# A change to a kernel

A Trainium2 kernel in raw Bass. Each change is traced through the code before it is run; then its result is given, and at the end why.

## The inputs

From the reference program:

~~~python
kernel_name = 'mk_hybrid_d2_jaxref_r8_95c5ce'
~~~

The reference program's inputs, by name, type and shape:

~~~text
L0_attn_a_h: float32 [16, 256, 128]
L0_attn_a_w_qc: float32 [128, 32]
L0_attn_a_w_qup: float32 [32, 512]
L0_attn_a_w_k: float32 [128, 64]
L0_attn_a_w_v: float32 [128, 64]
L0_attn_a_g_qnorm: float32 [64]
L0_attn_a_g_knorm: float32 [64]
L0_attn_a_w_gate: float32 [64, 3]
L0_attn_a_b_gate: float32 [3]
L0_attn_a_sink_logit: float32 [8]
L0_attn_a_w_out_group: float32 [2, 256, 64]
L0_attn_a_w_out: float32 [128, 128]
L0_attn_b_Wq: float32 [128, 128]
L0_attn_b_bq: float32 [128]
L0_attn_b_Wk: float32 [128, 128]
L0_attn_b_bk: float32 [128]
L0_attn_b_Wv: float32 [128, 128]
L0_attn_b_bv: float32 [128]
L0_attn_b_Wo: float32 [128, 128]
L0_attn_b_bo: float32 [128]
L0_ffn_gate_w: float32 [8, 128]
L0_ffn_w1: float32 [8, 512, 128]
L0_ffn_w2: float32 [8, 128, 512]
L0_ffn_w3: float32 [8, 512, 128]
L1_attn_a_Wq: float32 [64, 1024]
L1_attn_a_Wk: float32 [64, 256]
L1_attn_a_Wv: float32 [64, 256]
L1_attn_a_Wo: float32 [1024, 128]
L1_attn_a_q_phase_angle: float32 [16]
L1_attn_a_alibi_log_slopes: float32 [16]
L1_attn_b_ln1_w: float32 [4, 128]
L1_attn_b_ln1_b: float32 [4, 128]
L1_attn_b_attn_w: float32 [4, 128, 384]
L1_attn_b_attn_b: float32 [4, 384]
L1_attn_b_aproj_w: float32 [4, 128, 128]
L1_attn_b_aproj_b: float32 [4, 128]
L1_attn_b_ln2_w: float32 [4, 128]
L1_attn_b_ln2_b: float32 [4, 128]
L1_attn_b_fc_w: float32 [4, 128, 512]
L1_attn_b_fc_b: float32 [4, 512]
L1_attn_b_mproj_w: float32 [4, 512, 128]
L1_attn_b_mproj_b: float32 [4, 128]
L1_ffn_w_gate: int32 [384, 128]
L1_ffn_w_up: int32 [384, 128]
L1_ffn_w_down: int32 [128, 384]
~~~

## The kernel

This version passes the check below. Parts that the changes do not touch are left out, as marked.

~~~python
import math
from contextlib import ExitStack
import numpy as np
import concourse.bass as bass
from concourse import mybir
ALU = mybir.AluOpType
ACT = mybir.ActivationFunctionType
AX_X = mybir.AxisListType.X
F32 = mybir.dt.float32
I32 = mybir.dt.int32
U32 = mybir.dt.uint32
P = 128
# ... lines 13 to 20 left out
ST = SEQ // P
# ... lines 22 to 29 left out
        self.sem, self.per = sem, per
    def start(self, eng):
        eng.sem_inc(self.sem, 2 * self.per)
    def at(self, chunk, n):
        return (chunk + 2) * self.per + n
# ... lines 35 to 70 left out
class Norm:
    def __init__(self, nc, ctx, name, x, ident, tiles, ps=None, bank_free=None, gain=None, shift=None):
        CT = self.tiles = tiles
        CW = CT * P
        def sb(n, shape):
            return ctx.enter_context(nc.sbuf_tensor(f"{name}_{n}", shape, F32))
# ... lines 77 to 87 left out
        self.ps = ctx.enter_context(nc.psum_tensor(f"{name}_psT", [P, CW], F32)) if ps is None else ps[:, 0:CW]
# ... lines 89 to 108 left out
    def on_vector(self, dve, c):
        CT = self.tiles
        for t in range(CT):
            dve.bn_stats(self.stats[:, t, :], self.x[:, c * CT + t, :]).then_inc(self.stat_done.sem, 1)
        dve.wait_ge(self.pow_done.sem, self.pow_done.at(c - 1, 1))
        dve.wait_ge(self.xn_done.sem, self.xn_done.at(c - 1, CT))
        dve.wait_ge(self.stat_done.sem, self.stat_done.at(c, CT))
        dve.sem_inc(self.turns, 1)
        for t in range(CT):
            dve.bn_aggr(self.mv[:, t, :], self.stats[:, t, :]).then_inc(self.mv_done.sem, 1)
# ... lines 119 to 152 left out
def feed_forward(nc, name, x, ident, w1, w3, w2, blocks):
    with Phase() as ctx:
        def sb(n, shape):
            return ctx.enter_context(nc.sbuf_tensor(f"{name}_{n}", shape, F32))
        def ps(n, shape):
            return ctx.enter_context(nc.psum_tensor(f"{name}_{n}", shape, F32))
# ... lines 159 to 234 left out
        def _(dve):
# ... lines 236 to 246 left out
            for c in range(2):
                norm.on_vector(dve, c)
# ... lines 249 to 251 left out
            def body(c, u):
                norm.on_vector(dve, c + 2)
# ... lines 254 to 281 left out
def routed_experts(nc, name, x, ident, w1, w3, w2, gate_w, consts, slots_in, slots_out, slot, share, scattered):
    E, EH, EB, G, GROUPS, SLOT_TILES = M0.E, M0.EH, M0.EB, M0.G, M0.GROUPS, M0.SLOT_TILES
    order, upper, ones, tile_at = consts
    with Phase() as ctx:
        def sb(n, shape, dt=F32):
            return ctx.enter_context(nc.sbuf_tensor(f"{name}_{n}", shape, dt))
        def ps(n, shape):
            return ctx.enter_context(nc.psum_tensor(f"{name}_{n}", shape, F32))
        def sem(n):
            return ctx.semaphore(nc, f"{name}_{n}")
# ... lines 292 to 306 left out
        with nc.Block() as block:
# ... lines 308 to 330 left out
            def _(dve):
# ... lines 332 to 334 left out
                def front(c, u):
                    dve.wait_ge(kept.sem, kept.at(c - 1, 2))
                    dve.sem_inc(norm.turns, 1)
                    norm.on_vector(dve, c)
# ... lines 339 to 623 left out
        at = c * ST + t
# ... lines 625 to 644 left out
def mixed_attention(nc, x, ident, w, on_sync):
    H, HD, NB, X, C = A0.H, A0.HD, A0.NB, A0.X, A0.C
    HP = H // 2
    with Phase() as ctx:
        def sb(n, shape):
            return ctx.enter_context(nc.sbuf_tensor(f"mix_{n}", shape, F32))
        def ps(n, shape):
            return ctx.enter_context(nc.psum_tensor(f"mix_{n}", shape, F32))
        def sem(n):
            return ctx.semaphore(nc, f"mix_{n}")
# ... lines 655 to 722 left out
        turned = signal("turned", 6 * ST)
# ... lines 724 to 787 left out
        def _(pool):
            norm.start(nc, pool=pool)
            turned.start(pool)
            def project(c, u):
                for t in range(ST):
                    pool.wait_ge(prepared.sem, prepared.at(c, t + 1))
                    pool.sem_inc(norm.turns, 1)
                    pool.tensor_scalar(ms[:, t, :], ss[:, t, :], 1.0 / HD, 1e-6, ALU.mult,
                                       ALU.add).then_inc(turned.sem, 1)
                    pool.wait_ge(turned.sem, turned.at(c, 2 * t + 1))
                    pool.tensor_tensor(rms[:, t, :], ms[:, t, :], half[:, t, :], ALU.pow).then_inc(turned.sem, 1)
                for t in range(ST):
# ... lines 800 to 802 left out
                    for n, to in enumerate((rc, rs)):
                        pool.tensor_tensor(to[:], head, rope[:, t, n:n + 1, :].to_broadcast([P, H + 1, 32]),
                                           ALU.mult).then_inc(turned.sem, 1)
                    pool.wait_ge(turned.sem, turned.at(c, k + 2))
                    pool.tensor_tensor(qk[:, t, :, 0:16], rc[:, :, 0:16], rs[:, :, 16:32],
                                       ALU.subtract).then_inc(turned.sem, 1)
                    pool.tensor_tensor(qk[:, t, :, 16:32], rc[:, :, 16:32], rs[:, :, 0:16],
                                       ALU.add).then_inc(turned.sem, 1)
                    pool.wait_ge(turned.sem, turned.at(c, k + 4))
# ... lines 812 to 819 left out
        def _(pe):
# ... lines 821 to 847 left out
            def turn_queries(c, t):
                pe.wait_ge(turned.sem, turned.at(c, 2 * ST + 4 * (t + 1)))
# ... lines 850 to 1023 left out
        def _(dve):
# ... lines 1025 to 1031 left out
            def scale_rows(c):
                for t in range(ST):
                    dve.wait_ge(turned.sem, turned.at(c, 2 * t + 2))
# ... lines 1035 to 1037 left out
            def gain_keys(c):
                for t in range(ST):
                    dve.wait_ge(turned.sem, turned.at(c, 2 * ST + 4 * (t + 1)))
# ... lines 1041 to 1120 left out
            def beside(sc, st, c, u, t, fc, ft):
# ... lines 1122 to 1124 left out
                for h in range(H):
# ... lines 1126 to 1137 left out
                    if t == 1 and h == 1:
                        norm.on_vector(dve, c + 2)
# ... lines 1140 to 1146 left out
            norm.on_vector(dve, 0)
# ... lines 1148 to 1153 left out
            norm.on_vector(dve, 1)
# ... lines 1155 to 1164 left out
def single_attention(nc, x, ident, w, results):
    HD = D
    with Phase() as ctx:
        def sb(n, shape):
            return ctx.enter_context(nc.sbuf_tensor(f"one_{n}", shape, F32))
        def ps(n, shape):
            return ctx.enter_context(nc.psum_tensor(f"one_{n}", shape, F32))
        def sem(n):
            return ctx.semaphore(nc, f"one_{n}")
# ... lines 1174 to 1309 left out
        def _(dve):
# ... lines 1311 to 1314 left out
            def statistics(c, u):
# ... lines 1316 to 1318 left out
                norm.on_vector(dve, c)
# ... lines 1320 to 1370 left out
def grouped_attention(nc, x, ident, w, results):
    H, HD, KVH, HP, IN, REP, OH = G1.H, G1.HD, G1.KVH, G1.HP, G1.IN, G1.REP, G1.OH
    F = 3 + HP // 2
    with Phase() as ctx:
        def sb(n, shape):
            return ctx.enter_context(nc.sbuf_tensor(f"grp_{n}", shape, F32))
        def ps(n, shape):
            return ctx.enter_context(nc.psum_tensor(f"grp_{n}", shape, F32))
        def sem(n):
            return ctx.semaphore(nc, f"grp_{n}")
# ... lines 1381 to 1584 left out
        def _(act):
# ... lines 1586 to 1594 left out
            def turned(c, t, h):
                n = t * H + h
                act.wait_ge(e_tr.sem, e_tr.at(c, n + 1))
                act.wait_ge(o_mm.sem, o_mm.at(c, n - 1))
                act.activation(eT[:, n % 2, 0:t + 1, :],
                               ps_t[n % 2][:, 0:keys(t)].rearrange("p (b q) -> p b q", b=t + 1),
                               ACT.Copy).then_inc(e_ev.sem, 1)
            def normal(c, u):
                norm.on_scalar(act, c, u, (front_mm.sem, front_mm.at(c - 2, F)))
            def beside(sc, st, c, u, t):
                for h in range(H):
                    turned(c, t, h)
# ... lines 1607 to 1617 left out
        def _(dve):
# ... lines 1619 to 1657 left out
            def beside(sc, st, c, u, t):
                for h in range(H):
# ... lines 1660 to 1664 left out
                    if t == 0 and h == 2:
                        combine.settle(dve, c + 1)
                        norm.on_vector(dve, c + 1)
# ... lines 1668 to 1686 left out
            norm.on_vector(dve, 0)
# ... lines 1688 to 1701 left out
def spectral_layers(nc, rows_x, ident, w):
    HD, WRAP, HB = H1.HD, H1.WRAP, H1.HB
    with Phase() as ctx:
        def sb(n, shape):
            return ctx.enter_context(nc.sbuf_tensor(f"spec_{n}", shape, F32))
        def ps(n, shape):
            return ctx.enter_context(nc.psum_tensor(f"spec_{n}", shape, F32))
        def sem(n):
            return ctx.semaphore(nc, f"spec_{n}")
# ... lines 1711 to 1749 left out
        norm_a = Norm(nc, ctx, "spec_a", x, ident, ST, ps=ps_n, gain=ln[:, 0:1], shift=ln[:, 1:2])
        norm_c = Norm(nc, ctx, "spec_c", x, ident, ST, ps=ps_n, gain=ln[:, 2:3], shift=ln[:, 3:4])
        norm_a.bank_free = lambda c: (norm_c.xT_done.sem, norm_c.xT_done.at(max(c - 3, -2) if isinstance(c, int)
                                                                            else c - 3, 1))
        norm_c.bank_free = lambda c: (norm_a.xT_done.sem, norm_a.xT_done.at(c + 2, 1))
# ... lines 1755 to 1757 left out
        d_ev = signal("d_ev", ST)
# ... lines 1759 to 1761 left out
        cosined = signal("cosined", 2)
# ... lines 1763 to 1810 left out
        with nc.Fori(0, H1.LAYERS) as layer:
# ... lines 1812 to 1830 left out
            with nc.Block() as block:
                @block.gpsimd
                def _(pool):
                    norm_a.start(nc, pool=pool)
# ... lines 1835 to 1837 left out
                    def differences(c, u):
                        pool.wait_ge(norm_a.xT_done.sem, norm_a.xT_done.at(c, 1))
                        pool.wait_ge(d_mm.sem, d_mm.at(c - 2, ST))
                        pool.tensor_tensor(dT[:, u, 1:SEQ], norm_a.xT[:, u, 1:SEQ], norm_a.xT[:, u, 0:SEQ - 1],
                                           ALU.subtract).then_inc(diffed.sem, 1)
                    def multiply(c, u):
                        pool.wait_ge(cosined.sem, cosined.at(c, 2))
# ... lines 1845 to 1847 left out
                                               ALU.mult).then_inc(crossed.sem, 1)
                    def multiplied(c):
                        pool.wait_ge(crossed.sem, crossed.at(c, 4))
                        pool.tensor_tensor(cross[:, 0, :, :], cross[:, 0, :, :], cross[:, 1, :, :],
                                           ALU.add).then_inc(crossed.sem, 1)
                        pool.tensor_tensor(cross[:, 2, :, :], cross[:, 2, :, :], cross[:, 3, :, :],
                                           ALU.subtract).then_inc(crossed.sem, 1)
                        pool.wait_ge(crossed.sem, crossed.at(c, 6))
                        pool.wait_ge(hamilton.sem, hamilton.at(c - 1, HAM))
                        pool.tensor_tensor(comp[:, 3, :, :], cross[:, 0, :, :], cross[:, 2, :, :],
                                           ALU.subtract).then_inc(crossed.sem, 1)
                    for c in range(2):
                        norm_a.on_pool(pool, c)
                        differences(c, c)
                    norm_a.on_pool(pool, 2)
                    multiply(0, 0)
                    multiplied(0)
                    def body(c, u):
                        multiply(c + 1, 1 - u)
                        differences(c + 2, u)
                        multiplied(c + 1)
                        norm_c.on_pool(pool, c)
                        norm_a.on_pool(pool, c + 3)
                    pairs(pool, body)
                @block.tensor
                def _(pe):
                    norm_a.start(nc, pe=pe)
                    norm_c.start(nc, pe=pe)
                    for s in (x_mm, d_mm, w_mm, z_mm, y_mm, m_mm, h_mm):
                        s.start(pe)
                    def project(c, u, t):
                        pe.wait_ge(norm_a.xT_done.sem, norm_a.xT_done.at(c, 1))
                        pe.wait_ge(x_ev.sem, x_ev.at(c, t))
                        pe.matmul(ps_x[:], norm_a.xT[:, u, t * P:(t + 1) * P], qkv_w[:], start=True,
                                  stop=True).then_inc(x_mm.sem, 1)
                    def project_differences(c, u):
                        pe.wait_ge(diffed.sem, diffed.at(c, 1))
                        for t in range(ST):
                            pe.wait_ge(d_ev.sem, d_ev.at(c, t))
                            pe.matmul(ps_d[:], dT[:, u, t * P:(t + 1) * P], qkv_w[:, :, HD:WRAP], start=True,
                                      stop=True).then_inc(d_mm.sem, 1)
                    def turn(c):
                        pe.wait_ge(hamilton.sem, hamilton.at(c, HAM))
                        pe.wait_ge(w_ev.sem, w_ev.at(c - 1, 1))
                        for t in range(ST):
                            last = pe.transpose(ps_w[:, t * P:(t + 1) * P], product[:, t, :], ident[:])
                        last.then_inc(w_mm.sem, 1)
                    def to_frequencies(c):
                        pe.wait_ge(w_ev.sem, w_ev.at(c, 1))
                        pe.wait_ge(filtered.sem, filtered.at(c - 1, 1))
                        pe.matmul(ps_z[:], hartley[:], wT[:], start=True, stop=True).then_inc(z_mm.sem, 1)
                    def bias(b):
                        pe.matmul(ps_y[:], one[0:1, :], b[0:1, :].unsqueeze(1).to_broadcast([1, ST, D]),
                                  start=True, stop=False, skip_group_check=True)
                    def back(c):
                        pe.wait_ge(filtered.sem, filtered.at(c, 1))
                        for t in range(ST):
                            last = pe.matmul(ps_y[:, t, :], z[:, t * P:(t + 1) * P], head_proj[:], start=False,
                                             stop=(t == ST - 1), skip_group_check=True)
                        last.then_inc(y_mm.sem, 1)
                    def hidden(c, u):
                        pe.wait_ge(norm_c.xT_done.sem, norm_c.xT_done.at(c, 1))
                        for i in range(2):
                            pe.wait_ge(h_ev.sem, h_ev.at(c - 1, 2 * i + 2))
                            for b in range(2 * i, 2 * i + 2):
                                last = pe.matmul(ps_h[i][:, b % 2, :], fc_w[:, b * P:(b + 1) * P],
                                                 norm_c.xT[:, u, :], start=True, stop=True)
                            last.then_inc(h_mm.sem, 1)
                    def out(c):
                        pe.wait_ge(y_add.sem, y_add.at(c, 1))
                        bias(mp_b)
                        for b in range(HB):
                            pe.wait_ge(h_ev.sem, h_ev.at(c, b + 1))
                            for t in range(ST):
                                last = pe.matmul(ps_y[:, t, :], hT[:, b, t * P:(t + 1) * P], mp_w[:, b, :],
                                                 start=False, stop=(t == ST - 1 and b == HB - 1),
                                                 skip_group_check=True)
                        last.then_inc(m_mm.sem, 1)
                    for c in range(2):
                        norm_a.on_tensor(pe, c)
                        project(c, c, 0)
                        project_differences(c, c)
                        project(c, c, 1)
                    def body(c, u):
                        turn(c)
                        to_frequencies(c)
                        pe.wait_ge(m_add.sem, m_add.at(c - 1, 1))
                        bias(proj_b)
                        norm_a.on_tensor(pe, c + 2)
                        back(c)
                        project(c + 2, u, 0)
                        project_differences(c + 2, u)
                        project(c + 2, u, 1)
                        norm_c.on_tensor(pe, c)
                        hidden(c, u)
                        out(c)
                    pairs(pe, body)
                @block.scalar
                def _(act):
                    norm_a.start(nc, act=act)
                    norm_c.start(nc, act=act)
                    for s in (d_ev, scaled, cosined, w_ev, h_ev):
                        s.start(act)
                    def normal(c, u):
                        act.wait_ge(diffed.sem, diffed.at(c - 2, 1))
                        norm_a.on_scalar(act, c, u, (x_mm.sem, x_mm.at(c - 2, ST)))
                    def differences(c, u):
                        act.wait_ge(hamilton.sem, hamilton.at(c - 2, HAM))
                        for t in range(ST):
                            act.wait_ge(d_mm.sem, d_mm.at(c, t + 1))
                            act.activation(diff[:, u, t, :, :], ps_d[:], ACT.Copy).then_inc(d_ev.sem, 1)
                    def turns(c, u):
                        act.wait_ge(x_ev.sem, x_ev.at(c, ST))
                        values = rows[:, u, :, :, HD:WRAP]
# ... lines 1962 to 1970 stand in the diff
                    def turned(c):
                        act.wait_ge(w_mm.sem, w_mm.at(c, 1))
                        act.wait_ge(z_mm.sem, z_mm.at(c - 1, 1))
                        act.activation(wT[:], ps_w[:], ACT.Copy).then_inc(w_ev.sem, 1)
                    def gelu(c):
                        act.wait_ge(m_mm.sem, m_mm.at(c - 1, 1))
                        for b in range(HB):
                            act.wait_ge(h_mm.sem, h_mm.at(c, b // 2 + 1))
                            act.activation(hT[:, b, :], ps_h[b // 2][:, b % 2, :], ACT.Gelu,
                                           bias=fc_b[:, b:b + 1]).then_inc(h_ev.sem, 1)
                    for c in range(2):
# ... lines 1982 to 1995 stand in the diff
                def _(dve):
                    norm_a.start(nc, dve=dve)
                    norm_c.start(nc, dve=dve)
                    for s in (x_ev, parted, hamilton, filtered, y_add, m_add):
                        s.start(dve)
                    def two(c):
                        return x[:, bass.ts(c, ST), :]
                    def add_bias(c, u, t):
                        dve.wait_ge(x_mm.sem, x_mm.at(c, t + 1))
                        dve.tensor_tensor(rows[:, u, t, :, :], ps_x[:], qkv_b[:], ALU.add).then_inc(x_ev.sem, 1)
                    def part_turns(c):
                        dve.wait_ge(scaled.sem, scaled.at(c, 2))
                        dve.scalar_tensor_tensor(turns_of[:].rearrange("p t a d -> p (t a d)"),
                                                 whole[:].rearrange("p t a d -> p (t a d)"), ROUND,
                                                 turns_of[:].rearrange("p t a d -> p (t a d)"), ALU.subtract,
                                                 ALU.subtract).then_inc(parted.sem, 1)
                    SIGNS = [(ALU.subtract, ALU.add, ALU.subtract), (ALU.add, ALU.subtract, ALU.add),
                             (ALU.subtract, ALU.add, ALU.add)]
                    def multiply(c, u, i):
                        products(c, u, i)
                        sums(c, i)
# ... lines 2017 to 2024 stand in the diff
                        p0 = 4 * (i % 2)
                        done = 7 * i
                        dve.wait_ge(hamilton.sem, hamilton.at(c, done + 2))
                        dve.tensor_tensor(part[:, p0, :, :], part[:, p0, :, :], part[:, p0 + 1, :, :],
                                          SIGNS[i][0]).then_inc(hamilton.sem, 1)
                        dve.wait_ge(hamilton.sem, hamilton.at(c, done + 4))
                        dve.tensor_tensor(part[:, p0 + 2, :, :], part[:, p0 + 2, :, :],
                                          part[:, p0 + 3, :, :], SIGNS[i][1]).then_inc(hamilton.sem, 1)
# ... lines 2033 to 2039 stand in the diff
                            else:
# ... lines 2041 to 2046 stand in the diff
                        dve.wait_ge(hamilton.sem, hamilton.at(c, 25))
                        dve.tensor_tensor(comp[:, 2, :, :], comp[:, 2, :, :], comp[:, 3, :, :],
                                          ALU.add).then_inc(hamilton.sem, 1)
                        dve.wait_ge(w_mm.sem, w_mm.at(c - 1, 1))
                        dve.wait_ge(hamilton.sem, hamilton.at(c, 27))
                        dve.tensor_tensor(product[:], comp[:, 0, :, :], comp[:, 2, :, :],
                                          ALU.subtract).then_inc(hamilton.sem, 1)
                    def filter_rows(c):
                        dve.wait_ge(z_mm.sem, z_mm.at(c, 1))
                        dve.wait_ge(y_mm.sem, y_mm.at(c - 1, 1))
                        dve.tensor_tensor(z[:], ps_z[:], filt[:], ALU.mult).then_inc(filtered.sem, 1)
                    def add_attention(c):
                        dve.wait_ge(y_mm.sem, y_mm.at(c, 1))
                        dve.tensor_tensor(two(c), ps_y[:], two(c), ALU.add).then_inc(y_add.sem, 1)
                    def statistics_c(c):
                        dve.wait_ge(y_add.sem, y_add.at(c, 1))
                        dve.sem_inc(norm_c.turns, 1)
                        norm_c.on_vector(dve, c)
                    def add_gelu(c):
                        dve.wait_ge(m_mm.sem, m_mm.at(c, 1))
                        dve.tensor_tensor(two(c), ps_y[:], two(c), ALU.add).then_inc(m_add.sem, 1)
                    for c in range(2):
                        norm_a.on_vector(dve, c)
                        norm_a.on_vector_scale(dve, c)
                        add_bias(c, c, 0)
                        add_bias(c, c, 1)
                        part_turns(c)
# ... lines 2074 to 2080 stand in the diff
                        filter_rows(c)
                        sums(c + 1, 0)
                        add_attention(c)
                        statistics_c(c)
                        add_bias(c + 2, u, 0)
                        products(c + 1, 1 - u, 1)
                        norm_c.on_vector_scale(dve, c)
# ... lines 2088 to 2096 stand in the diff
            ctx.clear(nc)
        with nc.Block() as block:
            @block.vector
            def _(dve):
                dve.tensor_tensor(rows_x[:, 0:TILES, :], rows_x[:, 0:TILES, :], x[:, 0:TILES, :], ALU.add)
        ctx.clear(nc)
def build(nc, a):
    with ExitStack() as ctx:
        def sb(n, shape, dt=F32):
            return ctx.enter_context(nc.sbuf_tensor(n, shape, dt))
        def sem(n):
            return ctx.enter_context(nc.semaphore(n))
        E, EH = 8, 512
        EB = EH // P
        F_H = 384
        FB = F_H // P
        x = sb("x", [P, TILES + 2 * CT, D])
        ident = sb("ident", [P, P])
        order = sb("order", [P, E])
        upper = sb("upper", [P, P])
        ones = sb("ones", [P, P])
        tile_at = sb("tile_at", [P, M0.TABLE_TILES])
        zeros = sb("zeros", [P, D])
        moe_gate = sb("moe_gate", [P, E])
        moe_w1 = sb("moe_w1", [P, E * EH])
        moe_w3 = sb("moe_w3", [P, E * EH])
        moe_w2 = sb("moe_w2", [P, E * EB, D])
        ff_w1 = sb("ff_w1", [P, F_H])
        ff_w3 = sb("ff_w3", [P, F_H])
        ff_w2 = sb("ff_w2", [P, FB, D])
        ff_i1 = sb("ff_i1", [P, F_H], I32)
        ff_i3 = sb("ff_i3", [P, F_H], I32)
        ff_i2 = sb("ff_i2", [P, FB, D], I32)
        loaded = sem("loaded")
        dequant = sem("dequant")
        later_loaded = sem("later_loaded")
        scatter_sems = [sem(f"scattered{i}") for i in range(2)]
        gather_sems = [sem(f"gathered{i}") for i in range(2)]
        slot = sb("slot", [P, TILES + 2 * CT, 2], U32)
        share = sb("share", [P, 2, TILES + 2 * CT])
        slots_in = nc.dram_tensor("slots_in", (M0.TABLE_TILES, P, D), F32).ap()
        slots_out = nc.dram_tensor("slots_out", (M0.SLOT_TILES, P, D), F32).ap()
        stored = sem("stored")
        rows = a["h"].rearrange("b (t p) d -> p (b t) d", p=P)
        first = [(x[:, 0:TILES, :], rows), (ident[:], a["ident"])]
        later = [(slots_in.rearrange("t p d -> p t d"), zeros[:].unsqueeze(1).to_broadcast([P, M0.TABLE_TILES, D])),
                 (order[:], a["order"]), (upper[:], a["upper"]), (tile_at[:], a["tile_at"]),
                 (moe_gate[:], a["moe_gate"]), (moe_w1[:], a["moe_w1"]), (moe_w3[:], a["moe_w3"]),
                 (moe_w2[:], a["moe_w2"].rearrange("(n p) d -> p n d", p=P)),
                 (ff_i1[:], a["ff_w1"]), (ff_i3[:], a["ff_w3"]),
                 (ff_i2[:], a["ff_w2"].rearrange("(n p) d -> p n d", p=P))]
        with nc.Block() as block:
            @block.sync
            def _(sp):
                for to, of in first:
                    sp.dma_start(to, of).then_inc(loaded, 16)
                sp.wait_ge(loaded, 16 * len(first))
            @block.gpsimd
            def _(pool):
                pool.memset(x[:, TILES:TILES + 2 * CT, :], 0.0)
                pool.memset(ones[:], 1.0)
                pool.memset(zeros[:], 0.0)
        def load_later(sp):
            for to, of in later:
                sp.dma_start(to, of).then_inc(later_loaded, 16)
        mixed_attention(nc, x, ident, a, load_later)
        with nc.Block() as block:
            @block.sync
            def _(sp):
                sp.wait_ge(later_loaded, 16 * len(later))
            @block.vector
            def _(dve):
                dve.wait_ge(later_loaded, 16 * len(later))
                for to, of in ((ff_w1, ff_i1), (ff_w3, ff_i3), (ff_w2, ff_i2)):
                    dve.tensor_scalar(to[:], of[:], float(np.float32(1.0 / 127.0)), None,
                                      ALU.mult).then_inc(dequant, 1)
        groups = M0.GROUPS // 2
        gathers = [0, 0]
        for n in range(2):
            routed_experts(nc, f"moe{n}", x, ident, moe_w1, moe_w3, moe_w2, moe_gate,
# ... lines 2177 to 2194 left out
def kernel(**inputs):
# ... lines 2196 to 2199 left out
    def turned(a, *axes):
        return np.ascontiguousarray(np.transpose(a, axes))
    arrays = {
# ... lines 2203 to 2207 left out
        "moe_gate": turned(np_in["L0_ffn_gate_w"], 1, 0),
        "moe_w1": turned(np_in["L0_ffn_w1"], 2, 0, 1).reshape(D, -1),
        "moe_w3": turned(np_in["L0_ffn_w3"], 2, 0, 1).reshape(D, -1),
        "moe_w2": turned(np_in["L0_ffn_w2"], 0, 2, 1).reshape(-1, D),
        "ff_w1": turned(np_in["L1_ffn_w_gate"], 1, 0),
        "ff_w3": turned(np_in["L1_ffn_w_up"], 1, 0),
        "ff_w2": turned(np_in["L1_ffn_w_down"], 1, 0),
# ... lines 2215 to 2225 left out
    turn = 1.0 / 10000.0 ** (np.arange(16, dtype=f32) * 2.0 / 32)
    angle = (np.arange(SEQ, dtype=f32)[:, None] * turn.astype(f32)[None, :]).astype(f32)
# ... lines 2228 to 2233 left out
    arrays.update({
        "a_qc": turned(np_in["L0_attn_a_w_qc"], 1, 0),
        "a_qup": np_in["L0_attn_a_w_qup"],
        "a_group": turned(np_in["L0_attn_a_w_out_group"], 2, 0, 1),
        "a_out": turned(np_in["L0_attn_a_w_out"].reshape(2, 64, D), 1, 0, 2),
# ... lines 2239 to 2254 left out
    arrays.update({
        "b_wq": turned(np_in[b + "Wq"], 1, 0), "b_wk": turned(np_in[b + "Wk"], 1, 0),
        "b_wv": turned(np_in[b + "Wv"], 1, 0), "b_wo": turned(np_in[b + "Wo"], 1, 0),
# ... lines 2258 to 2262 left out
    arrays.update({
# ... lines 2264 to 2266 left out
        "c_wo": turned(np_in[g + "Wo"].reshape(G1.HP, P, D), 1, 0, 2),
# ... lines 2268 to 2279 left out
        at = 2 * np.pi * (np.arange(n)[:, None] * np.arange(n)[None, :] % n) / n
# ... lines 2281 to 2289 left out
    arrays.update({
# ... lines 2291 to 2296 left out
        "d_fc_b": turned(np_in[e + "fc_b"].reshape(LAY, H1.HB, P), 0, 2, 1),
        "d_mp_w": turned(np_in[e + "mproj_w"].reshape(LAY, H1.HB, P, D), 0, 2, 1, 3),
# ... lines 2299 to 2309 left out
~~~

## The check

Each version is built for the chip and then run in the instruction-level simulator with its race detector on. The run must end, and the outputs must be finite and agree with the reference within bounds. A version can fail by a data race, a semaphore race, a deadlock, NaN or inf, wrong values, a read of memory that it has not written, or a refusal by the build. The simulator fills memory that was never written with NaN and refuses most reads of bytes that still belong to an earlier tile.

## Change 1, to the kernel above

~~~diff
--- before.py
+++ after.py
@@ -1962,9 +1962,10 @@
                         act.activation(turns_of[:], values, ACT.Copy, scale=1 / (2 * math.pi)).then_inc(scaled.sem, 1)
                         act.activation(whole[:], values, ACT.Copy, scale=1 / (2 * math.pi),
                                        bias=ROUND).then_inc(scaled.sem, 1)
-                    def cosines(c, u):
+                    def magnitudes(c):
                         act.wait_ge(parted.sem, parted.at(c, 1))
                         act.activation(whole[:], turns_of[:], ACT.Abs).then_inc(cosined.sem, 1)
+                    def cosines(c, u):
                         act.wait_ge(cosined.sem, cosined.at(c, 1))
                         act.activation(cosine[:, u, :, :, :], whole[:], ACT.Sin, bias=quarter[:, 0:1],
                                        scale=-2 * math.pi).then_inc(cosined.sem, 1)
@@ -1982,14 +1983,17 @@
                         normal(c, c)
                         differences(c, c)
                         turns(c, c)
+                        magnitudes(c)
                         cosines(c, c)
+                    turned(0)
                     def body(c, u):
-                        turned(c)
                         normal(c + 2, u)
                         differences(c + 2, u)
                         norm_c.on_scalar(act, c, u, (h_mm.sem, h_mm.at(c - 2, 2)))
+                        gelu(c)
                         turns(c + 2, u)
-                        gelu(c)
+                        magnitudes(c + 2)
+                        turned(c + 1)
                         cosines(c + 2, u)
                     pairs(act, body)
                 @block.vector
@@ -2017,8 +2021,10 @@
                     def products(c, u, i):
                         p0 = 4 * (i % 2)
                         if i == 0:
-                            dve.wait_ge(cosined.sem, cosined.at(c, 2))
+                            dve.wait_ge(d_ev.sem, d_ev.at(c, ST))
                         for j in range(4):
+                            if i == 0 and j == 3:
+                                dve.wait_ge(cosined.sem, cosined.at(c, 2))
                             dve.tensor_tensor(part[:, p0 + j, :, :], part_of(u, j, 0), part_of(u, i ^ j, 1),
                                               ALU.mult).then_inc(hamilton.sem, 1)
                     def sums(c, i):
@@ -2033,7 +2039,7 @@
                         dve.wait_ge(hamilton.sem, hamilton.at(c, done + 6))
                         dve.tensor_tensor(comp[:, i, :, :], part[:, p0, :, :], part[:, p0 + 2, :, :],
                                           SIGNS[i][2]).then_inc(hamilton.sem, 1)
-                    def multiply_last(c, u):
+                    def last_products(c, u):
                         for i in range(4):
                             if i < 3:
                                 dve.wait_ge(hamilton.sem, hamilton.at(c, 7 * (i + 1)))
@@ -2041,6 +2047,7 @@
                                 dve.wait_ge(crossed.sem, crossed.at(c, 7))
                             dve.tensor_tensor(comp[:, i, :, :], comp[:, i, :, :], part_of(u, i, 2),
                                               ALU.mult).then_inc(hamilton.sem, 1)
+                    def last_sums(c):
                         dve.wait_ge(hamilton.sem, hamilton.at(c, 23))
                         dve.tensor_tensor(comp[:, 0, :, :], comp[:, 0, :, :], comp[:, 1, :, :],
                                           ALU.subtract).then_inc(hamilton.sem, 1)
@@ -2074,7 +2081,8 @@
                     norm_a.on_vector(dve, 2)
                     for i in range(3):
                         multiply(0, 0, i)
-                    multiply_last(0, 0)
+                    last_products(0, 0)
+                    last_sums(0)
                     norm_a.on_vector_scale(dve, 2)
                     def body(c, u):
                         products(c + 1, 1 - u, 0)
@@ -2088,9 +2096,10 @@
                         sums(c + 1, 1)
                         add_bias(c + 2, u, 1)
                         multiply(c + 1, 1 - u, 2)
+                        norm_a.on_vector(dve, c + 3)
+                        last_products(c + 1, 1 - u)
                         part_turns(c + 2)
-                        norm_a.on_vector(dve, c + 3)
-                        multiply_last(c + 1, 1 - u)
+                        last_sums(c + 1)
                         norm_a.on_vector_scale(dve, c + 3)
                         add_gelu(c)
                     pairs(dve, body)
~~~

### Trace

1. The diff, hunk by hunk.
 - ACT `cosines` is split. `magnitudes(c)` waits `parted` and writes `whole` by Abs; `cosines` keeps the wait on `cosined.at(c, 1)` and the Sin.
 - ACT schedule: `turned(0)` (reads `ps_w`, writes `wT`, waits `w_mm` and `z_mm`, raises `w_ev`) now stands before the loop. The body now calls `turned(c + 1)` between `magnitudes(c + 2)` and `cosines(c + 2, u)`, and `gelu(c)` comes before `turns(c + 2, u)`.
 - DVE `products`: for i == 0 it waits `d_ev.at(c, ST)` first, and `cosined.at(c, 2)` only before j == 3.
 - DVE `multiply_last` is split into `last_products` and `last_sums`.
 - DVE prologue: both halves are called in turn for chunk 0.
 - DVE body: `norm_a.on_vector(dve, c + 3)` and `last_products` come before `part_turns(c + 2)`, and `last_sums` after it.

2. `magnitudes`. The prologue calls it directly before `cosines`, as one function did before. In the body it waits `parted.at(c + 2, 1)`, raised by DVE `part_turns(c + 2)`, which itself waits `scaled.at(c + 2, 2)` from the ACT `turns(c + 2)` just above. Does `part_turns` now sit behind something that needs ACT to pass `magnitudes`? Before it stand `norm_a.on_vector(c + 3)` and `last_products(c + 1)`. The latter waits `crossed.at(c + 1, 7)`. Pool gets there by `multiply(c + 1)`, which needs `cosined.at(c + 1, 2)` from the preceding ACT body, and by `differences(c + 2)`, which needs `norm_a.xT_done` of chunk c + 2, made by `normal(c + 2)` earlier in this ACT body. No printed line gives a cycle.

3. The buffers `whole` and `turns_of`. ACT `turns(c + 2)` overwrites what Sin and Abs of chunk c + 1 read. Its `x_ev.at(c + 2, ST)` wait needs DVE `add_bias(c + 2, u, 1)`, and DVE issues that after `products(c + 1, 1 - u, 0)`, whose j == 3 wait on `cosined.at(c + 1, 2)` has passed. The ordering survives the move of that wait within the same call.

4. Early products. For i == 0, j = 0, 1, 2 the operands are `part_of(u, j, 0)` and `part_of(u, j, 1)`. The body of `part_of` is left out, so which component is `cosine` cannot be read. The split suggests index 3. What about `rows`, which DVE itself wrote? The Trainium skill's VectorE page says the DRAIN does not make a same-engine read-after-write safe. DVE `part_turns(c + 1)` ran in the preceding body and waited `scaled.at(c + 1, 2)`, which ACT raises only after `act.wait_ge(x_ev.sem, x_ev.at(c, ST))` for that chunk. So DVE's own writes are covered. `diff` is covered by the new `d_ev` wait, whose full value ST marks both ACT writes as done.

5. `last_products` and `last_sums`. Increment order on `hamilton` is unchanged: 21 from three `multiply` groups, four products to 25, then the sums. `part_turns` raises only `parted`, and touches neither `comp` nor `product`. `last_sums` still waits 23, 25, 27 and `w_mm.at(c - 1, 1)`. For chunk c + 1 that last wait is `w_mm.at(c, 1)`, raised by PE `turn(c)` at the head of PE body c.

6. `gelu(c)` before `turns(c + 2)`. It waits `h_mm.at(c, 1)` and `h_mm.at(c, 2)`, raised by PE `hidden(c, u)` after `project(c + 2, u, 1)`. That project waits `x_ev.at(c + 2, 1)`, from DVE `add_bias(c + 2, u, 0)`. DVE reaches it without anything from ACT `turns(c + 2)`. `norm_c.on_scalar` still precedes `gelu`. Nothing circular appears.

7. `turned` in steady state. Prologue: `turned(0)` waits `w_mm.at(0, 1)`. PE `turn(0)` in body 0 needs `hamilton.at(0, HAM)`, reached in the DVE prologue from `cosined` of chunk 0, already issued by ACT. It proceeds. Body 0 on ACT: `turned(1)` waits `w_mm.at(1, 1)`, raised by PE `turn(1)` in PE body 1. PE gets there after `out(0)`, which needs `h_ev` of chunk 0 from `gelu(0)`, now above `turned(1)`. It also needs `hamilton.at(1, HAM)`, made by `last_sums(1)` in DVE body 0. `z_mm.at(0, 1)` comes from `to_frequencies(0)`. A middle trip, c = 5, runs likewise: `turned(6)` is served by `turn(6)` of PE body 6. ACT is now always asking for a product of the following PE body.

8. The last trip. Let the loop call body with c = 0 .. N-1. `pairs` itself is left out, but it is given only the engine and the body, and the matching waits of all engines on the same c need one common range. Does PE make anything for chunk N on `w_mm`? `turn` is called in one place only, at the head of PE `body(c, u)`. After `pairs(pe, body)` the printed text goes straight to `@block.scalar`, so no epilogue exists. The other look-ahead work (`project(c + 2, ...)`, `multiply(c + 1, ...)`) has a producer running equally far ahead; `turn` has not.

9. Counting `w_mm`. `start` adds 2 * per, each `turn` adds 1, and `at(chunk, n)` is `(chunk + 2) * per + n`. For `turned(c)` to pass in the earlier version at every c, 2 * per + c + 1 must reach (c + 2) * per + 1, so per is 1. The final value is 2 + N. ACT body N-1 calls `turned(N)`, which waits for `w_mm.at(N, 1)` = N + 3. With N = 8, for instance, the semaphore ends at 10 and the wait wants 11. Nothing else in the printed block raises `w_mm`; ACT calls `turned` N + 1 times against N turns.

10. Can anything release it? `ctx.clear(nc)` stands after the block, and ACT never leaves the block. PE in its last body finishes `out(N-1)`, since `gelu(N-1)` has been issued, and has no more instructions. DVE computes `last_sums(N)`, but that raises `hamilton`, which no further `turn` consumes. So the wait stays one short in layer 0 already, independent of timing.

11. Weighing. The races looked for in steps 3 and 4 are closed by `scaled`, `x_ev`, `cosined` and `d_ev` waits, with `part_of` the only unseen point. The certain fault is the last `turned(c + 1)` on ACT, with no `turn(c + 1)` on PE. It is met on every schedule at the end of the first spectral layer. The forecast is a hang.

Verdict before the run: it deadlocks (chance of passing: 4 in 100).

### Result

The version deadlocked.

~~~text
DeadlockException: Deadlock detected!
simulate(): machine quiescent with 5 timeline(s) still parked — deadlock:
  Core 0: PL waits for PE, PE waits for PL.
  The program has branches, so an instruction said to be still to come may never run.
  Core 0: PL is stuck at I-11184 (EventSemaphore, just before kernel.py:59): barrier_Pool_Activation_PE_DVE_SP_gather (Sem96) is 3 and must be >= 4. PE I-10112 (Drain, just after kernel.py:1823) adds 1 on each pass of its loop, and PE is stuck in that loop at I-11178; 31 more instructions would add to it.
  Core 0: PE is stuck at I-11178 (EventSemaphore): barrier_Pool_Activation_PE_DVE_SP_release (Sem97) is 0 and must be >= 1. PL I-10120 (EventSemaphore, just before kernel.py:103) adds 4 on each pass of its loop, and PL is stuck in that loop at I-11184; 7 more instructions would add to it.
  Core 0: DVE is stuck at I-11180 (EventSemaphore): barrier_Pool_Activation_PE_DVE_SP_release (Sem97) is 0 and must be >= 1. PL I-10120 (EventSemaphore, just before kernel.py:103) adds 4 on each pass of its loop, and PL is stuck in that loop at I-11184; 7 more instructions would add to it.
  Core 0: SP is stuck at I-11182 (EventSemaphore): barrier_Pool_Activation_PE_DVE_SP_release (Sem97) is 0 and must be >= 1. PL I-10120 (EventSemaphore, just before kernel.py:103) adds 4 on each pass of its loop, and PL is stuck in that loop at I-11184; 7 more instructions would add to it.
  ... the rest is left out
~~~

## Trying a fix

Steps 7 to 10 found it: ACT's last `turned(c + 1)` has no matching `turn`. Sem96 is 3 of 4 at PL, while PE, DVE and SP wait for Sem97 to reach 1 from 0, so Activation's arrival is missing; its own line is cut.

~~~diff
--- before.py
+++ after.py
@@ -1929,6 +1929,6 @@
                         project_differences(c, c)
                         project(c, c, 1)
+                    turn(0)
                     def body(c, u):
-                        turn(c)
                         to_frequencies(c)
                         pe.wait_ge(m_add.sem, m_add.at(c - 1, 1))
@@ -1942,4 +1942,5 @@
                         hidden(c, u)
                         out(c)
+                        turn(c + 1)
                     pairs(pe, body)
                 @block.scalar
~~~

PE now issues N + 1 turns, so `w_mm` reaches N + 3. Its order stays `out(c)`, `turn(c + 1)`, `to_frequencies(c + 1)`, with one extra turn at the end. That turn needs `hamilton` of chunk N from `last_sums(N)` and `w_ev.at(N - 1, 1)` from `turned(N - 1)`, both supplied. No new cycle appears. The remaining risk is a fault hidden by the hang, chiefly the unseen `part_of` and its early products. Chance of passing: 88 in 100.

The patched version passed the check.

The pass confirms that one more `turn` on PE meets ACT's last wait; the patched version was not run on a chip. The patch cures the fault. PE's order of work stays as it was, plus one turn of chunk N, whose product no later trip uses. The look-ahead of ACT is kept. Leaving `turn(c)` at the head of the body and adding a `turn` of chunk N after `pairs(pe, body)` would give PE the same order of work; that form was not run. The two hunks were tested together, so neither is proven alone.

## Why change 1 failed

The deciding rule comes from the code: each wait needs its increments, up to the last trip. Before the change, ACT's `turned(c)` and PE's `turn(c)` stood in the bodies of the same index, so the calls matched one for one on every trip.

The extra turn has its input, because DVE's `last_sums(c + 1)` runs equally far ahead. The Trainium skill's page on debugging hangs lists unsatisfiable semaphore waits as a cause, so a chip would hang too (not run).

The trace in hindsight. The forecast of a hang was right. Step 8 decided it: `turn` is called "in one place only", at the head of the PE body, while ACT looks one chunk ahead. The count in step 9 holds.

Step 4 rested on the left-out `part_of`, and steps 8 and 9 inferred the range of `pairs` and the per-chunk count of `w_mm`. The printed barrier state fits step 10, with PE and DVE past their work, but the shown part of the message does not say which layer stopped.

The patched version keeps the early products, and its pass settles step 4's doubt for the simulator only.

To carry over. When a software-pipelined loop moves a consumer one chunk ahead and adds a prologue call, count its calls against the producer's through the last trip. If the consumer still looks ahead on the last trip, a producer called once per body at the old index, and nowhere else, leaves the final wait one increment short.
